# A change to a kernel

A Trainium2 kernel in raw Bass. Each change is traced through the code before it is run; then its result is given, and at the end why.

## The inputs

From the reference program:

~~~python
kernel_name = 'mk_recurrent_d2_jaxref_r8_9a9610'
~~~

The reference program's inputs, by name, type and shape:

~~~text
L0_attn_x: float32 [8, 512, 128]
L0_attn_W_dq: float32 [64, 128]
L0_attn_W_uq: float32 [128, 64]
L0_attn_W_dkv: float32 [64, 128]
L0_attn_W_uk: float32 [128, 64]
L0_attn_W_uv: float32 [128, 64]
L0_attn_W_o: float32 [128, 128]
L0_ffn_w1: float32 [8, 128, 64]
L0_ffn_b1: float32 [8, 64]
L0_ffn_w2: float32 [8, 64, 128]
L0_ffn_b2: float32 [8, 128]
L0_ffn_centroids: float32 [8, 128]
L0_ffn_w_route: float32 [8, 128]
L1_attn_Wk: float32 [64, 128]
L1_attn_bk: float32 [64]
L1_attn_Wv: float32 [128, 128]
L1_attn_bv: float32 [128]
L1_attn_Wq: float32 [64, 128]
L1_attn_bq: float32 [64]
L1_attn_gamma: float32 [128]
L1_attn_beta: float32 [128]
L1_ffn_weight: float32 [128, 128]
~~~

## The kernel

This version passes the check below. Parts that the changes do not touch are left out, as marked.

~~~python
from contextlib import ExitStack
import concourse.bass as bass
from concourse import mybir
ALU = mybir.AluOpType
ACT = mybir.ActivationFunctionType
F32 = mybir.dt.float32
BF16 = mybir.dt.bfloat16
AX_X = mybir.AxisListType.X
P = 128
HEADS, HD = 16, 8
EXPERTS, HID = 8, 64
DS = 64
VK = 128 + DS
LR = 0.01
LN_EPS = 1e-5
NORM_EPS = 1e-12
NEG = -1e30
PARTS = 3
QUAD = 32
STACK_DMAS, WRITE_DMAS = 6, 6
# ... lines 21 to 26 stand in the diff
UNITS = 10
ONES = 1 + 0x3F80 / 2 ** 23
LEVELS = 7
SQ = 32
IN_SQUARE = 4
A_PIECES = ("xnt", "q", "k", "logits", "gt", "m_rows0", "h0", "h1", "h2", "h3", "v", "gb0", "gb1", "gb2", "gb3", "m_rows1", "out")
C0_PIECES = ("c_xn2t", "c_kt", "c_vk", "c_gram", "lev_a1", "lev_a2", "lev_a3", "lev_a4", "lev_a5", "lev_a6",
             "lev_d1", "lev_d2", "lev_d3", "lev_d4", "lev_d5", "c_u0", "c_u1", "c_u2", "c_u3", "c_r1", "c_r2", "c_r3", "c_y0", "c_y1", "c_y2")
# ... lines 35 to 71 left out
PLAN_SECOND = ("load_x", "ln1_stats", "ln1_rstd", "ln1_norm", "xnt", "q", "k", "stacks0", "stacks1")
PLAN_NEXT = ("rn", "logits", "gates", "gate_norm", "gt", "h0", "h1", "h2", "h3", "gelu", "v", "m_parts0", "m_rows0", "m_parts1")
PLAN_OLDER = ("c_u3", "c_y3", "c_out")
PLAN_CURRENT = ("gb0", "gb1", "gb2", "gb3", "out", "pv0", "pv1", "pv2", "yt", "x1", "m_rows1", "zero_state")
SEQUENCES = 8
class SecondLayer:
    TILES3, TILES2 = 10, 5
    def __init__(self, tiles3, tiles2, vk, squares, small, banks):
# ... lines 80 to 83 left out
        self.diag, self.inv_sq, self.invT_sq, self.a_sq = (squares4[:, n, :].rearrange("p (i c) -> p i c", c=SQ) for n in range(4))
# ... lines 85 to 91 left out
class Seq:
    def __init__(self, c):
        self.c, self.parity = c, c % 2
    def count(self, per, k):
        return self.c * per + k
def head_of(grp, hh):
    return FH * (grp // FILLS) + FILLS * hh + grp % FILLS
def iteration(second, nxt, cur, prev, older, plan=PLAN):
    for step in range(1 + max(at[0] for at in plan)):
        for u in range(UNITS):
            if step < GROUPS:
                yield "unit", (cur, nxt, step, u)
            for name in plan.get((step, u), []):
# ... lines 105 to 110 left out
                of = second if name in PLAN_SECOND else nxt if name in PLAN_NEXT else \
                    cur if name in PLAN_CURRENT or name.startswith("last:") else older if name in PLAN_OLDER else prev
                name = name.removeprefix("last:").removeprefix("prev:")
                if of is not None:
                    yield name, (of, step) if name in ("pv0", "pv1") else (of, step - 1) if name in ("pv2", "yt") else (of,)
# ... lines 116 to 125 left out
def numbers(pieces, last_apart=False):
    table, count = {}, [0, 0]
    for piece, at in schedule():
        if piece in pieces:
            own = int(last_apart and at[0].c == SEQUENCES - 1)
            table[at[0].c, piece] = count[own]
            count[own] += 1
# ... lines 133 to 135 left out
def after(eng, sem, value):
    if value > 0:
        eng.wait_ge(sem, value)
def two_layers(nc, x_in, W_dq, W_uq, W_dkv, W_uk, W_uv, W_o, w1_in, b1_in, w2_in, b2_in, cent_in, route_in,
               Wk_in, bk_in, Wv_in, bv_in, Wq_in, bq_in, gamma_in, beta_in, sign_in, out):
    SEQS, TOK, D = x_in.shape
    NT = TOK // P
# ... lines 143 to 146 left out
    with ExitStack() as ctx:
        def sb(name, shape, dt=F32):
            return ctx.enter_context(nc.sbuf_tensor(name, shape, dt))
# ... lines 150 to 153 left out
        ps_s = psum("ps_s", [P, 2, 512])
        ps_e = psum("ps_e", [P, 2, 512])
# ... lines 156 to 160 left out
        identb = sb("identb", [P, P], BF16)
        negmask = sb("negmask", [P, P], BF16)
        eye_sq = sb("eye_sq", [P, SQ])
        low_sq = sb("low_sq", [P, SQ])
        up_sq = sb("up_sq", [P, IN_SQUARE, SQ])
        strict = sb("strict", [P, P])
        pick = sb("pick", [MAXROW, NC, P], BF16)
# ... lines 168 to 173 stand in the diff
        uqT = sb("uqT", [QL, P])
        oT = sb("oT", [P, P])
        wqeT = sb("wqeT", [P, P])
        keffT = sb("keffT", [KVL, P])
        veff = sb("veff", [KVL, P])
        w_q = sb("w_q", [P, P])
        w_k = sb("w_k", [P, P])
# ... lines 181 to 192 left out
        b2p = sb("b2p", [MAXROW, PARTS, P], BF16)
# ... lines 194 to 204 left out
        qst = [sb(f"qst{p}", [P, HEADS, TOK], BF16) for p in range(2)]
        kst = [sb(f"kst{p}", [P, HEADS, TOK], BF16) for p in range(2)]
        vaug = sb("vaug", [P, NT, HEADS, 32])
# ... lines 208 to 212 left out
        xnT = [sb(f"xnT{p}", [P, TOK]) for p in range(2)]
# ... lines 214 to 216 left out
        parts = [sb(n, [P, PARTS, TOK], BF16) for n in ("qparts", "kparts")]
        rest = [xn[:, :, :].rearrange("p i d -> p (i d)"), sb("krest", [P, TOK])[:, :]]
# ... lines 219 to 229 left out
        gparts = sb("gparts", [P, NT, PARTS, QUAD], BF16)
        gT = sb("gT", [MAXROW, TOK], BF16)
        hid = sb("hid", [P, NC, TOK])
        tG = sb("tG", [P, TOK])
        cand = sb("cand", [P, NT, HEADS, 3])
        nm = sb("nm", [P, NT, HALF_HEADS])
        nmrest = sb("nmrest", [P, NT, HALF_HEADS])
        mparts = sb("mparts", [P, NT, PARTS, 32], BF16)
        mrow = sb("mrow", [PARTS * 32, TOK], BF16)
        prob = sb("prob", [P, UNITS, 512])
        yT = sb("yT", [P, TOK])
# ... lines 241 to 245 left out
        body = SecondLayer([tile3(sb(f"second{n}", [P, TOK])[:, :]) for n in range(SecondLayer.TILES3)],
                           [sb(f"second_flat{n}", [P, TOK])[:, :] for n in range(SecondLayer.TILES2)],
                           sb("vk", [P, NT, VK])[:, :, :], [sb(n, [P, P])[:, :] for n in ("rhs", "u_sb", "state")], small,
                           (ps_c0[:, :], ps_c1[:, :]))
        done = [t[:, 2 * n:2 * n + 2, :].bitcast(F32) for t in (qst[0], kst[0]) for n in range(HEADS // 2)]
        small = [[None, sb(f"last_{n}", shape)] for n, shape in (
            ("stats", [P, NT, 6]), ("mv", [P, NT, 2]), ("vare", [P, 2, NT]), ("rstd", [P, 2, NT]))]
        last = SecondLayer([t.rearrange("p a (x d) -> p (a x) d", d=P) for t in done[:SecondLayer.TILES3]],
                           [t.rearrange("p a c -> p (a c)") for t in done[SecondLayer.TILES3:SecondLayer.TILES3 + SecondLayer.TILES2]],
                           parts[0][:, :, :].rearrange("p r q -> p (r q)").bitcast(F32).rearrange("p (i d) -> p i d", i=NT),
                           [rest[1][:, P * n:P * n + P] for n in range(3)], small, (ps_s[:, 0, :], ps_s[:, 1, :]))
# ... lines 257 to 263 stand in the diff
        s_filled s_emptied e_filled e_emptied
        stats0 stats1 mv0 mv1 var0 var1 rstd0 rstd1 norm0 norm1 norm2
        ss_ready ssm_ready rn_ready hi_ready mid_ready parts_ready
        cos_ready top_ready keep_ready dlt_ready ex_ready gm_ready gsum_ready grec_ready gate_ready
        ghi_ready grest_ready gmid_ready gparts_ready gelu_ready tg_ready
        nm_ready mhi_ready mrest_ready mmid_ready mparts_ready
        rden_ready attg_ready x1_ready y3_filled early_ready sy_ready
        diag_ready dtmp_ready inv1_ready invt_ready pair_ready blocks_ready turned_ready tf_ready syg_ready out_ready""".split()
        S = {n: sem(n) for n in names}
        second_names = """c0_filled c0_emptied c1_filled c1_emptied stats1 mv1 var1 rstd1 norm1 norm2
        diag_ready dtmp_ready inv1_ready invt_ready pair_ready blocks_ready turned_ready tf_ready syg_ready out_ready stored""".split()
        body.S = S
        last.S = {n: sem("last_" + n) for n in second_names}
# ... lines 277 to 281 left out
        def half(t, lv, a):
            return t[:, :, :].rearrange("p i (n a w) -> p i n a w", a=2, w=1 << lv)[:, :, :, a, :]
        def half_bank(bank, lv, a):
            return bank[:, :].rearrange("p (i n a w) -> p i n a w", i=NT, a=2, w=1 << lv)[:, :, :, a, :]
        def bcast(ap, axis, n):
            ap = ap.unsqueeze(axis)
            shape = list(ap.shape)
            shape[axis] = n
            return ap.to_broadcast(shape)
        def run(pieces):
            for name, at in schedule():
                if name in pieces:
                    pieces[name](*at)
# ... lines 295 to 300 left out
        loads = [
            (w2s[:, :, :], w2_in.rearrange("(c a) f d -> (a f) c d", a=2))] + [
            (b2f[QUAD * r:QUAD * r + PARTS * EXPERTS, :], bcast(b2_in, 0, PARTS)) for r in range(PARTS)] + [
# ... lines 304 to 313 left out
        def _(sp):
            sp.dma_start(xn[:, :, :], x_view[0]).then_inc(S["x_loaded"], 16)
            for dst, src in q_loads:
                sp.dma_start(dst, src).then_inc(S["q_loaded"], 16)
            for dst, src in k_loads:
                sp.dma_start(dst, src).then_inc(S["k_loaded"], 16)
            sp.dma_start(att[:, :, :], x_view[1]).then_inc(S["second_loaded"], 16)
            sp.dma_start(w1s[:, :, :], w1_in.rearrange("e d f -> d e f")).then_inc(S["expert_loaded"], 16)
            sp.wait_ge(S["small_zeroed"], 1)
            for dst, src in zero_loads + loads:
                sp.dma_start(dst, src).then_inc(S["loaded"], 16)
            def dram(view, b):
                return view[b.c]
            def load_residual(b):
                after(sp, S["x1_ready"], b.count(1, 0))
                sp.dma_start(x_res[:, :, :], dram(x_view, b)).then_inc(S["res_loaded"], 16)
            def load_x(b):
# ... lines 331 to 337 stand in the diff
                for r, ready in enumerate(("hi_ready", "mid_ready", "parts_ready")):
                    for t in tensors:
                        sp.wait_ge(S[ready], b.count(2, t + 1))
                        to = (q_scratch[b.parity][:, r], k_scratch[b.parity][r])[t]
                        sp.dma_start(to.rearrange("d h q -> h d q"), parts[t][:, r, :]).then_inc(S["scratch_written"], 16)
            def load_stacks(b, half):
                heads = slice(HALF_HEADS * half, HALF_HEADS * (half + 1))
                span = slice(HALF_HEADS * TOK * half, HALF_HEADS * TOK * (half + 1))
                loaded = S[f"stack_loaded{half}_{b.parity}"]
                after(sp, S["e_filled"], b.count(GROUPS * UNITS, GROUPS * UNITS * (half - 3) // 2))
                sp.wait_ge(S["scratch_written"], 16 * b.count(WRITE_DMAS, WRITE_DMAS))
# ... lines 349 to 360 stand in the diff
                sp.dma_start(max_scratch, mrow[:, :]).then_inc(S["mscratch_written"], 16)
                sp.wait_ge(S["mscratch_written"], b.count(32, 16 * half + 16))
# ... lines 363 to 368 stand in the diff
                sp.wait_ge(S["ones_ready"], 1)
                for p in range(2):
                    sp.dma_start(kst[p][PAIRS:SROWS, :, :], bcast(ones_bf[:, :], 1, HEADS)).then_inc(S["ones_loaded"], 16)
            def c_out(b):
                r, o = second_layer(b)
                if b.c == SEQS - 1:
                    return store_last(b, slice(NT - 1, NT), 2)
                sp.wait_ge(r.S["out_ready"], o.count(1, 1))
                sp.dma_start(dram(out_view, b), r.out_sb[:, :, :]).then_inc(r.S["stored"], 16)
            def store_last(b, tiles, n):
                sp.wait_ge(last.S["out_ready"], n)
                sp.dma_start(dram(out_view, b)[:, tiles, :], last.out_sb[:, tiles, :]).then_inc(last.S["stored"], 16)
            run({"gb0": load_residual, "load_x": load_x, "q": lambda b: write_parts(b, 0), "k": lambda b: write_parts(b, 1),
                     "stacks0": lambda b: load_stacks(b, 0), "stacks1": lambda b: load_stacks(b, 1),
                     "m_rows0": lambda b: m_rows(b, 0), "m_rows1": lambda b: m_rows(b, 1), "late_loads": load_late, "c_out": c_out,
                     "early_out": lambda b: store_last(b, slice(0, NT - 1), 1)})
            sp.wait_ge(body.S["stored"], 16 * (SEQS - 1))
            sp.wait_ge(last.S["stored"], 32)
        @block.gpsimd
        def _(pool):
            g = nc.gpsimd
            steps = [0]
            def chain(ins):
                steps[0] += 1
                ins.then_inc(S["mask_step"], 1)
                pool.wait_ge(S["mask_step"], steps[0])
# ... lines 395 to 397 left out
            g.tensor_copy(identb[:, :], ident[:, :]).then_inc(S["const_ready"], 1)
# ... lines 399 to 401 left out
            g.memset(halfpow[:, :, :], -0.5).then_inc(S["small_zeroed"], 1)
            chain(g.memset(body.state, 0.0))
            chain(g.memset(ones_row[:, :], 1.0))
            g.memset(ones_bf[:, :], 1.0).then_inc(S["ones_ready"], 1)
            def constants():
                chain(g.memset(negmask[:, :], 0.0))
                chain(g.affine_select(out=negmask[:, :], in_=negmask[:, :], compare_op=ALU.is_ge, fill=NEG, base=0,
                                      pattern=[[-1, P]], channel_multiplier=1))
                for n, t in enumerate((wkT[:, 0:DS], wqT[:, 0:DS])):
                    g.memset(t, 0.0).then_inc(S["const_ready"], 1)
                    pool.wait_ge(S["const_ready"], n + 2)
# ... lines 413 to 415 left out
                g.memset(gT[:, :], 0.0).then_inc(S["const_ready"], 1)
# ... lines 417 to 420 left out
            def masks():
                chain(g.memset(vaug[:, :, :, :], 0.0))
                for odd in range(FILLS):
                    chain(g.memset(vaug[:, :, odd:HEADS:FILLS, FW * odd + HD:FW * odd + HD + 1], 1.0))
                chain(g.memset(pick[:, :, :], 0.0))
                for r in range(PARTS):
                    chain(g.affine_select(out=pick[:, :, :].rearrange("p c (a f) -> p c a f", a=2),
                                          in_=pick[:, :, :].rearrange("p c (a f) -> p c a f", a=2),
                                          compare_op=ALU.not_equal, fill=1.0, base=-EXPERTS * r,
# ... lines 430 to 435 stand in the diff
                full = body.hn
                low = full[:, 0, :].rearrange("p (n a) -> p n a", a=2)[:, :, 0]
                chain(g.memset(full[:, :, :], 0.0))
                chain(g.memset(low, 1.0))
                chain(g.affine_select(out=low, in_=low, compare_op=ALU.is_equal, fill=0.0, base=-1,
                                      pattern=[[-2, P // 2]], channel_multiplier=1))
                for n in range(P // SQ):
                    sq = slice(SQ * n, SQ * n + SQ)
# ... lines 444 to 455 left out
                for n in range(P // SQ):
                    sq = slice(SQ * n, SQ * n + SQ)
# ... lines 458 to 487 left out
            def token_norms(b):
# ... lines 489 to 491 left out
                after(pool, S["norm1"], NT * (b.c - 1))
                after(pool, S["cos_ready"], b.count(1, 0))
                g.tensor_tensor(rn[:, :], ssm[:, :], halfpow[:, 0, :], ALU.pow).then_inc(S["rn_ready"], 1)
            def gates(b):
                pool.wait_ge(S["gate_ready"], b.count(1, 1))
                def rows(n):
                    return gparts[:, :, :, EXPERTS * n:EXPERTS * (n + 1)]
                g.tensor_copy(rows(0), bcast(gate[:, :, :], 2, PARTS)).then_inc(S["ghi_ready"], 1)
# ... lines 500 to 502 left out
                g.tensor_copy(rows(1), bcast(grest[:, :, :], 2, PARTS)).then_inc(S["gmid_ready"], 1)
                pool.wait_ge(S["gmid_ready"], b.count(1, 1))
                g.tensor_tensor(rows(2), bcast(grest[:, :, :], 2, PARTS), rows(1), ALU.subtract).then_inc(S["gparts_ready"], 1)
            def m_parts(b, half):
                H = HALF_HEADS
                pool.wait_ge(S["nm_ready"], b.count(2, half + 1))
                if half:
# ... lines 510 to 513 left out
                pool.wait_ge(S["mhi_ready"], b.count(2, half + 1))
                g.tensor_tensor(nmrest[:, :, :], nm[:, :, :], mparts[:, :, 0, 0:H], ALU.subtract).then_inc(S["mrest_ready"], 1)
                pool.wait_ge(S["mrest_ready"], b.count(2, half + 1))
                g.tensor_copy(mparts[:, :, 1, 0:H], nmrest[:, :, :]).then_inc(S["mmid_ready"], 1)
                pool.wait_ge(S["mmid_ready"], b.count(2, half + 1))
# ... lines 519 to 529 left out
            def c_gram(b):
                r, o = second_layer(b)
                pool.wait_ge(r.S["diag_ready"], o.count(P // SQ, P // SQ))
                g.tensor_tensor(r.a_sq, r.diag, bcast(low_sq[:, :], 1, NT), ALU.mult).then_inc(r.S["dtmp_ready"], 1)
                pool.wait_ge(r.S["dtmp_ready"], o.count(1, 1))
                g.tensor_tensor(r.inv_sq, bcast(eye_sq[:, :], 1, NT), r.a_sq, ALU.subtract).then_inc(r.S["inv1_ready"], 1)
                g.tensor_tensor(r.pair_up[:, 0, :, :], r.diag, bcast(up_sq[:, 0, :], 1, NT), ALU.mult).then_inc(r.S["pair_ready"], 1)
# ... lines 537 to 539 left out
            def c_out(b):
# ... lines 541 to 550 left out
                g.tensor_tensor(r.out_sb[:, :, :], x1[b.parity][:, :, :], r.syg[:, :, :], ALU.add).then_inc(r.S["out_ready"], 1)
            def c_ffn(b):
# ... lines 553 to 559 left out
                g.tensor_tensor(last.out_sb[:, :, :], x1[b.parity][:, :, :], last.syg[:, :, :], ALU.add).then_inc(S["early_ready"], 1)
# ... lines 561 to 571 left out
        def _(pe):
            mm, tr = nc.tensor.matmul, nc.tensor.transpose
            pe.wait_ge(S["const_ready"], 1)
            done = [0]
            def prep(ins):
                done[0] += 1
                ins.then_inc(S["prep_pe"], 1)
            def ready(n):
                pe.wait_ge(S["prep_out"], n)
            def before_maxima():
                pe.wait_ge(S["const_ready"], 4)
                keep_busy(8)
            def keep_busy(n):
                for _ in range(n):
                    mm(ps_e[:, 1, :].rearrange("p (a c) -> p a c", c=P), identb[:, :], bcast(identb[:, :], 1, 4), start=True, stop=True,
                       skip_group_check=True)
# ... lines 588 to 603 left out
            def prepare():
                pe.wait_ge(S["loaded"], LOADED)
# ... lines 606 to 609 left out
                pe.wait_ge(S["expert_loaded"], 16)
# ... lines 611 to 624 left out
            def settle():
                pe.wait_ge(S["masks_ready"], 2)
                pe.wait_ge(S["ones_loaded"], 32)
# ... lines 628 to 636 left out
            def tok(i):
                return slice(i * P, (i + 1) * P)
            def xnt(b):
                a_fill(b, "xnt")
                pe.wait_ge(S["norm0"], b.count(NT, NT))
                for i in range(NT):
                    last = tr(ps_a[:, tok(i)], x_tile(b)[:, i, :], ident[:, :])
# ... lines 644 to 646 left out
            def qk(b, n):
                bank = ps_a
                if b.c == 0 and n == 1:
                    bank = ps_v
# ... lines 651 to 653 left out
                mm(bank[:, :], (w_q, w_k)[n][:, :], xnT[b.parity][:, :], start=True, stop=True).then_inc(S["a_filled"], 1)
                if b.c == 0 and n == 1:
                    keep_busy(3)
            def v(b):
# ... lines 658 to 660 left out
                for i in range(NT):
                    last = mm(ps_a[:, tok(i)], xnT[b.parity][:, tok(i)], w_v[:, :], start=True, stop=True)
                last.then_inc(S["a_filled"], 1)
            def logits(b):
# ... lines 665 to 667 left out
                for i in range(NT):
                    last = mm(ps_a[:, 16 * i:16 * i + 16], xnT[b.parity][:, tok(i)], rwT[:, :], start=True, stop=True)
                last.then_inc(S["a_filled"], 1)
            def gt(b):
                a_fill(b, "gt")
                pe.wait_ge(S["gparts_ready"], b.count(1, 1))
                for i in range(NT):
                    last = tr(ps_a[:, :].bitcast(BF16)[0:MAXROW, tok(i)],
                              gparts[:, i, :, :].rearrange("p r e -> p (r e)"), identb[:, :])
                last.then_inc(S["a_filled"], 1)
            def h(b, c):
                a_fill(b, f"h{c}")
                mm(ps_a[:, :], w1s[:, 2 * c:2 * c + 2, :].rearrange("p e f -> p (e f)"), xnT[b.parity][:, :], start=True, stop=True)\
# ... lines 681 to 683 left out
            def gb(b, c):
                a_fill(b, f"gb{c}")
                mm(ps_a[:, :], pick[:, c, :], gT[:, :], start=True, stop=True).then_inc(S["a_filled"], 1)
            def out_piece(b):
                a_fill(b, "out")
                pe.wait_ge(S["b2_ready"], PARTS)
                for i in range(NT):
                    for c in range(NC):
                        mm(ps_a[:, tok(i)], hid[:, c, tok(i)], w2s[:, c, :], start=(i == 0 and c == 0), stop=False,
                           skip_group_check=True)
                    last = mm(ps_a[:, tok(i)], gT[:, tok(i)], b2s[:, :], start=False, stop=True, skip_group_check=True)
                last.then_inc(S["a_filled"], 1)
            def m_rows(b, half):
                a_fill(b, f"m_rows{half}")
                pe.wait_ge(S["mparts_ready"], b.count(2, half + 1))
                for i in range(NT):
                    last = tr(ps_a[:, :].bitcast(BF16)[0:PARTS * 32, tok(i)],
                              mparts[:, i, :, :].rearrange("p r h -> p (r h)"), identb[:, :])
                last.then_inc(S["a_filled"], 1)
            def unit(cur, nxt, grp, u):
                if nxt is not None:
                    s_unit(nxt, grp, u)
                if cur is not None:
                    e_unit(cur, grp, u)
                else:
                    keep_busy(1)
            def e_unit(b, grp, u):
                q, k = qst[b.parity], kst[b.parity]
                bank = u % 2
                after(pe, S["e_emptied"], b.count(GROUPS * UNITS, UNITS * grp + u - 1))
                if grp % 2 == 0 and u == 0:
# ... lines 715 to 745 stand in the diff
                if piece == 0:
                    after(pe, S["v_emptied"], b.count(2 * FILLS, 2 * (grp // FILLS)))
                    if grp == 0:
                        pe.wait_ge(S["v_ready"], b.count(1, 1))
                        pe.wait_ge(S["a_emptied"], A_NUMBER[b.c, "v"] + 1)
                pe.wait_ge(S["e_emptied"], b.count(GROUPS * UNITS, UNITS * grp + (4, 8, 10)[piece]))
                for j, u0, at in (((0, 0, 0),), ((1, 4, 0), (3, 4, 384)), ((2, 8, 0),))[piece]:
                    for hh in range(GH):
                        u, o = (u0 + hh, at) if j != 2 else (u0 + hh // 2, 256 * (hh % 2))
                        last = mm(ps_v[32 * hh:32 * hh + 32, P * j:TOK], vaug[:, j, head_of(grp, hh), :],
                                  prob[:, u, o:o + TOK - P * j], start=(j == 0 and grp % FILLS == 0),
                                  stop=(j == 2 and grp % FILLS == FILLS - 1), skip_group_check=True)
                last.then_inc(S["pv_used"], 1)
            def yt(b, grp):
                if grp % FILLS < FILLS - 1:
                    return
                pe.wait_ge(S["v_emptied"], b.count(2 * FILLS, 2 * (grp // FILLS) + 1))
                for i in range(NT):
                    last = tr(ps_v[:, tok(i)], yT[:, tok(i)], ident[:, :])
                last.then_inc(S["yt_filled"], 1)
            def c_xn2t(b):
# ... lines 767 to 769 left out
                for i in range(NT):
                    last = tr(r.ps_c0[:, tok(i)], r.xn2[:, i, :], ident[:, :])
                last.then_inc(r.S["c0_filled"], 1)
            def c_ht(b):
# ... lines 774 to 776 left out
                for i in range(NT):
                    last = tr(r.ps_c1[:, tok(i)], r.hn[:, i, :], ident[:, :])
                last.then_inc(r.S["c1_filled"], 1)
            def c_kt(b):
# ... lines 781 to 783 left out
                mm(r.ps_c0[:, :], wkT[:, :], r.hT[:, :], start=True, stop=True).then_inc(r.S["c0_filled"], 1)
            def c_qt(b):
                r, o = second_layer(b)
                c1_fill(b, "c_qt")
                mm(r.ps_c1[:, :], wqT[:, :], r.hT[:, :], start=True, stop=True).then_inc(r.S["c1_filled"], 1)
            def c_vk(b):
                r, o = second_layer(b)
                for bank, fill, filled, n in ((r.ps_c0, c0_fill, "c0_filled", "c_vk"), (r.ps_c1, c1_fill, "c1_filled", "c_vk")):
                    fill(b, n)
                    for m in range(2):
                        i = m if bank is r.ps_c0 else 2 + m
                        last = mm(bank[:, VK * m:VK * (m + 1)], r.hT[:, tok(i)], wvk[:, :], start=True, stop=True)
                    last.then_inc(r.S[filled], 1)
            def c_gram(b):
                r, o = second_layer(b)
                c0_fill(b, "c_gram")
                for i in range(NT):
                    last = mm(r.ps_c0[:, tok(i)], r.kT[:, tok(i)], r.kT[:, tok(i)], start=True, stop=True)
                last.then_inc(r.S["c0_filled"], 1)
                c1_fill(b, "c_gram")
                for i in range(NT):
                    last = mm(r.ps_c1[:, tok(i)], r.kT[:, tok(i)], r.qT[:, tok(i)], start=True, stop=True)
                last.then_inc(r.S["c1_filled"], 1)
            def squares(bank, lhsT, rhs, at):
                for i in range(NT):
                    for row, col in at:
                        last = mm(bank[SQ * col:SQ * col + SQ, SQ * i:SQ * i + SQ], lhsT(row, col, i), rhs[SQ * row:SQ * row + SQ, i, :],
                                  start=True, stop=True, skip_group_check=True)
# ... lines 812 to 815 left out
            H = 2 * SQ
            def lev_a(b, lv):
# ... lines 818 to 827 left out
                else:
                    pe.wait_ge(r.S["blocks_ready"], blocks_moved(b))
                    pe.wait_ge(r.S["turned_ready"], o.count(P // SQ, P // SQ))
                    for i in range(NT):
                        last = mm(r.ps_c0[H:P, H * i:H * i + H], r.gram[0:H, i, H:P], r.inv_lo[0:H, i, :], start=True, stop=True,
                                  skip_group_check=True)
# ... lines 834 to 837 left out
            def lev_d(b, lv):
# ... lines 839 to 851 left out
                else:
                    for i in range(NT):
                        last = mm(r.ps_c1[0:H, H * i:H * i + H], r.a_hi[H:P, i, :], r.invT[H:P, i, H:P], start=True, stop=True,
                                  skip_group_check=True)
# ... lines 856 to 868 left out
            def c_r(b, c):
                r, o = second_layer(b)
                c0_fill(b, f"c_r{c}")
                mm(r.ps_c0[:, 0:P], r.kT[:, tok(c)], r.state[:, :], start=True, stop=True).then_inc(r.S["c0_filled"], 1)
# ... lines 873 to 882 left out
            def c_y(b, c):
# ... lines 884 to 887 left out
                if c < NT - 1:
                    mm(r.ps_c0[:, 0:P], r.vk[:, c, VK - P:VK], r.u_sb[:, :], start=True, stop=True).then_inc(r.S["c0_filled"], 1)
# ... lines 890 to 911 left out
        def _(act):
# ... lines 913 to 917 left out
            def prep(n, dst, src, scale=None):
                act.wait_ge(S["prep_pe"], n)
                (copy(dst, src) if scale is None else nc.scalar.mul(dst, src, scale)).then_inc(S["prep_out"], 1)
# ... lines 921 to 929 left out
            def prepare():
                act.wait_ge(S["loaded"], LOADED)
                act.wait_ge(S["route_loaded"], 16)
                act.wait_ge(S["cent_rn_ready"], 1)
                nc.scalar.mul(rw[0:EXPERTS, :], nat["cent"][:, :], cent_rn[:, 1:2]).then_inc(S["prep_out"], 1)
                prep(6, vecT[:, :], ps_c0[:, 0:NC + 4])
                act.wait_ge(S["prep_out"], 7)
                nc.scalar.mul(bq_lr[:, :], vecT[:, NC + 3:NC + 4], LR).then_inc(S["prep_out"], 1)
                prep(7, rwT[:, :], ps_c1[:, 0:2 * EXPERTS])
            def prepare2():
                act.wait_ge(S["const_ready"], 4)
# ... lines 941 to 944 left out
                af(sgT[:, :], ps_c1[:, P:2 * P], ACT.Sign).then_inc(S["prep_sign"], 1)
                act.wait_ge(S["prep_sign"], 1)
                nc.scalar.mul(sgT[:, :], sgT[:, :], 0.5).then_inc(S["prep_out"], 1)
# ... lines 948 to 961 left out
            def xnt(b):
                a_full(b, "xnt")
                copy(xnT[b.parity][:, :], ps_a[:, :]).then_inc(S["a_emptied"], 1)
# ... lines 965 to 972 left out
            def v(b):
# ... lines 974 to 978 left out
                copy(vaug[:, :, 0:HEADS:FILLS, 0:HD], by_turn[:, :, :, 0, :]).then_inc(S["v_ready"], 1)
                copy(vaug[:, :, 1:HEADS:FILLS, FW:FW + HD], by_turn[:, :, :, 1, :]).then_inc(S["a_emptied"], 1)
# ... lines 981 to 983 left out
            def gt(b):
                a_full(b, "gt")
                copy(gT[:, :], ps_a[:, :].bitcast(BF16)[0:MAXROW, 0:TOK]).then_inc(S["a_emptied"], 1)
# ... lines 987 to 996 left out
            def m_rows(b, half):
                a_full(b, f"m_rows{half}")
                after(act, S["mscratch_written"], b.count(32, 16 * half))
                copy(mrow[:, :], ps_a[:, :].bitcast(BF16)[0:PARTS * 32, 0:TOK]).then_inc(S["a_emptied"], 1)
            def unit(cur, nxt, grp, u):
                if cur is None:
                    return
                act.wait_ge(S["e_filled"], cur.count(GROUPS * UNITS, UNITS * grp + u + 1))
                if u in (0, 4, 8):
                    after(act, S["pv_used"], cur.count(3 * GROUPS, 3 * (grp - 1) + u // 4 + 1))
                af(prob[:, u, :], ps_e[:, u % 2, :], ACT.Exp).then_inc(S["e_emptied"], 1)
            def pv(b, grp):
                if grp != FILLS - 1:
                    return
                act.wait_ge(S["pv_used"], b.count(3 * GROUPS, 3 * grp + 3))
# ... lines 1012 to 1028 left out
            def c_gram(b):
                r, o = second_layer(b)
                c0_full(b, "c_gram")
                for n in range(P // SQ):
                    sq = slice(SQ * n, SQ * n + SQ)
                    nc.scalar.mul(r.diag[sq, :, :], r.ps_c0[sq, :].rearrange("p (i d) -> p i d", i=NT)[:, :, sq], LR).then_inc(r.S["diag_ready"], 1)
# ... lines 1035 to 1070 left out
        def _(dve):
            vec = nc.vector
            def prepare():
                dve.wait_ge(S["loaded"], LOADED)
                vec.tensor_scalar(w2s[:, :, :], w2s[:, :, :], 0.5, None, ALU.mult).then_inc(S["prep_out2"], 1)
                vec.tensor_scalar(b2r[:, 0, :], b2f[:, :], 0.5, None, ALU.mult).then_inc(S["prep_out2"], 1)
                dve.wait_ge(S["prep_out2"], 2)
                vec.tensor_copy(b2p[:, 0, :], b2r[:, 0, :]).then_inc(S["prep_out2"], 1)
                dve.wait_ge(S["prep_out2"], 3)
                vec.tensor_tensor(b2r[:, 1, :], b2r[:, 0, :], b2p[:, 0, :], ALU.subtract).then_inc(S["prep_out2"], 1)
                dve.wait_ge(S["prep_out2"], 4)
                vec.tensor_copy(b2p[:, 1, :], b2r[:, 1, :]).then_inc(S["prep_out2"], 1)
                dve.wait_ge(S["prep_out2"], 5)
                vec.tensor_tensor(b2p[:, 2, :], b2r[:, 1, :], b2p[:, 1, :], ALU.subtract).then_inc(S["prep_out2"], 1)
                dve.wait_ge(S["prep_out2"], 6)
                for r in range(PARTS):
                    vec.tensor_copy(b2s[QUAD * r:QUAD * (r + 1), :], b2p[QUAD * r:QUAD * (r + 1), r, :]).then_inc(S["b2_ready"], 1)
            def before_maxima():
                dve.wait_ge(S["const_ready"], 4)
            def settle():
                dve.wait_ge(S["masks_ready"], 2)
                dve.wait_ge(S["prep_out"], PREP_OUT)
# ... lines 1093 to 1127 left out
            def split_rest(b, n):
                dve.wait_ge(S["hi_ready"], b.count(2, n + 1))
                after(dve, S["parts_ready"], b.count(2, 0))
                bank = ps_v if b.c == 0 and n == 1 else ps_a
                vec.tensor_tensor(rest[n], bank[:, :], parts[n][:, 0, :], ALU.subtract).then_inc(S["a_emptied"], 1)
# ... lines 1133 to 1137 left out
            def logits(b):
# ... lines 1139 to 1141 left out
                vec.tensor_tensor(coss[:, :, :], lg[:, :, 0:EXPERTS], bcast(rn[:, :], 2, EXPERTS), ALU.mult).then_inc(S["cos_ready"], 1)
# ... lines 1143 to 1153 left out
            def gate_norm(b):
# ... lines 1155 to 1162 left out
                vec.tensor_tensor(gate[:, :, :], gm[:, :, :], bcast(grec[:, :], 2, EXPERTS), ALU.mult).then_inc(S["gate_ready"], 1)
# ... lines 1164 to 1172 left out
            def unit(cur, nxt, mgrp, u):
                if nxt is None:
                    return
                i, keys, hds = S_UNIT[u]
# ... lines 1177 to 1183 left out
            def m_parts(b, half):
                dve.wait_ge(S["s_emptied"], b.count(GROUPS * UNITS, GROUPS * UNITS * (half + 1) // 2))
# ... lines 1186 to 1188 left out
            def pv(b, grp):
                if grp == GROUPS - 1:
                    dve.wait_ge(S["pv_used"], b.count(3 * GROUPS, 3 * grp + 3))
                    vec.tensor_copy(yT[:, :], ps_v[:, :]).then_inc(S["v_emptied"], 1)
            def yt(b, grp):
# ... lines 1194 to 1204 left out
                vec.tensor_tensor(att[:, :, w * fill:w * (fill + 1)].rearrange("p i (h d) -> p i h d", h=FH), y[:, :, :, 0:HD],
                                  bcast(rden[:, :, :], 3, HD), ALU.mult).then_inc(S["v_emptied"], 1)
# ... lines 1207 to 1225 left out
            def lev_d(b, lv):
                r, o = second_layer(b)
                H = P // 2
                def bank(t, rows, width):
                    return t[rows, 0:NT * width].rearrange("p (i c) -> p i c", c=width)
                if lv <= IN_SQUARE:
                    c0_full(b, f"lev_d{lv}")
                    vec.tensor_tensor(r.inv_sq, r.inv_sq, bank(r.ps_c0, slice(0, P), SQ), ALU.subtract).then_inc(r.S["c0_emptied"], 1)
                    dve.wait_ge(r.S["c0_emptied"], C0_NUMBER[b.c, f"lev_d{lv}"] + 1)
                    squares_turned(r)
                elif lv == IN_SQUARE + 1:
                    c0_full(b, f"lev_d{lv}")
                    rows = slice(SQ, 2 * SQ)
                    vec.tensor_scalar(r.inv_lo[rows, :, 0:SQ], bank(r.ps_c0, rows, SQ), -1.0, None, ALU.mult).then_inc(r.S["c0_emptied"], 1)
                    c1_full(b, f"lev_d{lv}")
                    rows = slice(0, SQ)
                    vec.tensor_scalar(r.invT[rows, :, SQ:2 * SQ], bank(r.ps_c1, rows, SQ), -1.0, None, ALU.mult).then_inc(r.S["invt_ready"], 1)
                    rows = slice(H, H + SQ)
                    vec.tensor_scalar(r.invT[rows, :, H + SQ:P], bank(r.ps_c1, rows, SQ), -1.0, None, ALU.mult).then_inc(r.S["c1_emptied"], 1)
                else:
                    c1_full(b, f"lev_d{lv}")
                    vec.tensor_scalar(r.invT[0:H, :, H:P], bank(r.ps_c1, slice(0, H), H), -1.0, None, ALU.mult).then_inc(r.S["c1_emptied"], 1)
# ... lines 1248 to 1263 left out
            def x1_piece(b):
# ... lines 1265 to 1271 left out
                vec.tensor_tensor(x1[b.parity][:, :, :], x_res[:, :, :], att[:, :, :], ALU.add).then_inc(S["x1_ready"], 1)
# ... lines 1273 to 1312 left out
S_UNIT = [(i, (P * i, P * i + P), (0, 1, 2, 3)) for i in range(4)] + [
# ... lines 1314 to 1337 left out
~~~

## The check

Each version is built for the chip and then run in the instruction-level simulator with its race detector on. The run must end, and the outputs must be finite and agree with the reference within bounds. A version can fail by a data race, a semaphore race, a deadlock, NaN or inf, wrong values, a read of memory that it has not written, or a refusal by the build. The simulator fills memory that was never written with NaN and refuses most reads of bytes that still belong to an earlier tile.

## Change 1, to the kernel above

~~~diff
--- before.py
+++ after.py
@@ -21,6 +21,9 @@
 PAIRS = PARTS * PARTS * HD
 MAXROW = 96
 SROWS = PAIRS + PARTS
+MROWS = 128 - SROWS
+EVEN = 48
+FIRST_WIDE = 2
 HALF_HEADS = 8
 GROUPS, GH = 4, 4
 FILLS, FH, FW = 2, 8, 16
@@ -168,6 +171,7 @@
         halfpow = sb("halfpow", [P, 2, 4])
         ones_row = sb("ones_row", [1, P])
         ones_bf = sb("ones_bf", [PARTS, TOK], BF16)
+        zeros_bf = sb("zeros_bf", [PARTS, TOK], BF16)
         nat = {n: sb("nat_" + n, s) for n, s in (
             ("dq", [QL, P]), ("uq", [P, QL]), ("dkv", [KVL, P]), ("uk", [P, KVL]), ("uv", [P, KVL]), ("o", [P, P]),
             ("wk", [DS, P]), ("wv", [P, P]), ("wq", [DS, P]), ("sg", [P, P]), ("cent", [EXPERTS, P]))}
@@ -257,7 +261,7 @@
         max_scratch = nc.dram_tensor("max_scratch", (PARTS * 32, TOK), BF16).ap()
         q_scratch = nc.dram_tensor("q_scratch", (2, HD, PARTS, HEADS, TOK), BF16).ap()
         k_scratch = nc.dram_tensor("k_scratch", (2, PARTS, HD, HEADS, TOK), BF16).ap()
-        names = """expert_loaded const_ready mask_step loaded ones_ready ones_loaded prep_pe prep_out prep_out2 prep_sign small_zeroed b2_ready
+        names = """expert_loaded pads_loaded0 pads_loaded1 zeros_ready const_ready mask_step loaded ones_ready ones_loaded prep_pe prep_out prep_out2 prep_sign small_zeroed b2_ready
         q_loaded k_loaded cent_loaded route_loaded second_loaded late_loaded cent_ss_ready cent_rn_ready masks_ready
         x_loaded res_loaded scratch_written stack_loaded0_0 stack_loaded1_0 stack_loaded0_1 stack_loaded1_1 mscratch_written mrow_loaded stored
         a_filled a_emptied c0_filled c0_emptied c1_filled c1_emptied pv_used yt_filled v_emptied v_ready
@@ -331,7 +335,7 @@
                 sp.wait_ge(S["parts_ready"], b.count(2, -1))
                 sp.dma_start(xn[:, :, :], dram(x_view, b)).then_inc(S["x_loaded"], 16)
             def write_parts(b, n):
-                after(sp, S[f"stack_loaded1_{b.parity}"], 16 * STACK_DMAS * (b.c // 2))
+                after(sp, S[f"stack_loaded1_{b.parity}"], 16 * (STACK_DMAS * (b.c // 2) + max(b.c // FIRST_WIDE - 1, 0)))
                 if b.c == 0 and n == 0:
                     return
                 tensors = (0, 1) if b.c == 0 else (n,)
@@ -349,12 +353,21 @@
                 q_rows = q_scratch[b.parity].rearrange("d r h q -> (d r) (h q)")[:, span]
                 k_rows = k_scratch[b.parity].rearrange("s d h q -> (s d) (h q)")[:, span]
                 n3 = PARTS * HD
+                if b.c >= FIRST_WIDE:
+                    sp.wait_ge(S["zeros_ready"], 1)
+                    sp.dma_start(qst[b.parity][PAIRS:SROWS, heads, :], bcast(zeros_bf[:, :], 1, HALF_HEADS)).then_inc(loaded, 16)
                 for s in range(PARTS):
                     sp.dma_start(qst[b.parity][n3 * s:n3 * s + n3, heads, :].rearrange("p h q -> p (h q)"), q_rows,
                                  max_dma_last_dim=1024).then_inc(loaded, 16)
                 for r in range(PARTS):
                     sp.dma_start(kst[b.parity][r:PAIRS:PARTS, heads, :].rearrange("p h q -> p (h q)"), k_rows,
                                  max_dma_last_dim=1024).then_inc(loaded, 16)
+            def load_pads(p):
+                few = MROWS - EVEN
+                for st, of in ((qst[p], identb), (kst[p], negmask)):
+                    for rows in (slice(few, MROWS), slice(0, few)):
+                        sp.dma_start(st[SROWS + rows.start:SROWS + rows.stop, :, :].rearrange("p h (i c) -> p (h i) c", c=P),
+                                     bcast(of[rows, :], 1, HEADS * NT)).then_inc(S[f"pads_loaded{p}"], 16)
             def m_rows(b, half):
                 sp.wait_ge(S["a_emptied"], A_NUMBER[b.c, f"m_rows{half}"] + 1)
                 after(sp, S["mrow_loaded"], b.count(32, 16 * half))
@@ -363,6 +376,8 @@
                 sp.dma_start(qst[b.parity][PAIRS:SROWS, HALF_HEADS * half:HALF_HEADS * (half + 1), :].rearrange("r h q -> r (h q)"),
                              max_scratch.rearrange("(r h) q -> r h q", r=PARTS)[:, 0:HALF_HEADS, :].rearrange("r h q -> r (h q)"),
                              max_dma_last_dim=4096).then_inc(S["mrow_loaded"], 16)
+                if half and b.c < 2:
+                    load_pads(b.parity)
             def load_late():
                 for dst, src in late_loads:
                     sp.dma_start(dst, src).then_inc(S["late_loaded"], 16)
@@ -430,6 +445,7 @@
                                           pattern=[[-2, NC], [-1, 2], [0, HID]], channel_multiplier=1))
                 pool.sem_inc(S["masks_ready"], 1)
             def masks2():
+                g.memset(zeros_bf[:, :], 0.0).then_inc(S["zeros_ready"], 1)
                 chain(g.memset(strict[:, :], 1.0))
                 chain(g.affine_select(out=strict[:, :], in_=strict[:, :], compare_op=ALU.is_gt, fill=0.0, base=0,
                                       pattern=[[1, P]], channel_multiplier=-1))
@@ -715,31 +731,42 @@
                     pe.wait_ge(S["mrow_loaded"], b.count(32, 8 * grp + 16))
                 todo = [(u, 0, 0)] if u < 4 else [(u - 4, 1, 0), (u - 4, 3, 384)] if u < 8 else \
                     [(2 * (u - 8), 2, 0), (2 * (u - 8) + 1, 2, 256)]
+                masked = MROWS if b.c >= FIRST_WIDE else 0
                 if u < 4:
-                    diag = ps_e[:, bank, 0:P].rearrange("p (a c) -> p a c", a=1)
+                    diag = ps_e[:, bank, masked:P].rearrange("p (a c) -> p a c", a=1)
                 else:
                     step = 384 if u < 8 else 256
-                    diag = ps_e[:, bank, :].rearrange("p (a c) -> p a c", c=P)[:, 0:step // P + 1:step // P, :]
-                mm(diag, negmask[:, :], bcast(identb[:, :], 1, len(todo)), start=True, stop=False, skip_group_check=True)
+                    diag = ps_e[:, bank, :].rearrange("p (a c) -> p a c", c=P)[:, 0:step // P + 1:step // P, masked:P]
+                mm(diag, negmask[:, :], bcast(identb[:, masked:P], 1, len(todo)), start=True, stop=False, skip_group_check=True)
                 for hh, j, at in todo:
                     hd = head_of(grp, hh)
-                    last = mm(ps_e[:, bank, at:at + TOK - P * j], k[0:SROWS, hd, tok(j)], q[0:SROWS, hd, P * j:TOK],
-                              start=False, stop=True, skip_group_check=True)
+                    if masked:
+                        last = mm(ps_e[:, bank, at:at + P], k[:, hd, tok(j)], q[:, hd, tok(j)],
+                                  start=False, stop=True, skip_group_check=True)
+                    own = P if masked else 0
+                    if P * j + own < TOK:
+                        last = mm(ps_e[:, bank, at + own:at + TOK - P * j], k[0:SROWS, hd, tok(j)], q[0:SROWS, hd, P * j + own:TOK],
+                                  start=False, stop=True, skip_group_check=True)
                 last.then_inc(S["e_filled"], 1)
             def s_unit(b, grp, u):
                 q, k = qst[b.parity], kst[b.parity]
                 bank = u % 2
                 after(pe, S["s_emptied"], b.count(GROUPS * UNITS, UNITS * grp + u - 1))
                 if grp % 2 == 0 and u == 0:
-                    pe.wait_ge(S[f"stack_loaded{grp // 2}_{b.parity}"], 16 * STACK_DMAS * (b.c // 2 + 1))
+                    pe.wait_ge(S[f"stack_loaded{grp // 2}_{b.parity}"], 16 * (STACK_DMAS * (b.c // 2 + 1) + b.c // FIRST_WIDE))
                 i, keys, hds = S_UNIT[u]
+                wide = b.c >= FIRST_WIDE
+                if b.c in (FIRST_WIDE, FIRST_WIDE + 1) and grp == 0 and u == 0:
+                    pe.wait_ge(S[f"pads_loaded{b.parity}"], 64)
+                rows, masked = (P, MROWS) if wide and u < NT else (PAIRS, 0)
                 for n, hh in enumerate(hds):
                     w = keys[1] - keys[0]
                     hd = head_of(grp, hh)
-                    last = mm(ps_s[:, bank, w * n:w * (n + 1)], q[0:PAIRS, hd, tok(i)], k[0:PAIRS, hd, keys[0]:keys[1]],
+                    last = mm(ps_s[:, bank, w * n:w * (n + 1)], q[0:rows, hd, tok(i)], k[0:rows, hd, keys[0]:keys[1]],
                               start=(n == 0), stop=True, skip_group_check=True)
                 if u < NT:
-                    last = mm(ps_s[:, bank, :].rearrange("p (a c) -> p a c", a=GH), identb[:, :], bcast(negmask[:, :], 1, GH),
+                    last = mm(ps_s[:, bank, :].rearrange("p (a c) -> p a c", a=GH)[:, :, masked:P], identb[:, :],
+                              bcast(negmask[:, masked:P], 1, GH),
                               start=False, stop=True, skip_group_check=True)
                 last.then_inc(S["s_filled"], 1)
             def pv(b, grp, piece):
~~~

### Trace

1. Hunks in order.
- Constants: `MROWS = 128 - SROWS`, `EVEN = 48`, `FIRST_WIDE = 2`. With PAIRS = 3·3·8 = 72, SROWS = 75, MROWS = 53.
- New SBUF tile `zeros_bf` [3, 512] bf16.
- New semaphores `pads_loaded0`, `pads_loaded1`, `zeros_ready`.
- `write_parts`: a new threshold on `stack_loaded1_p`.
- `load_stacks`: one extra DMA of zeros into qst rows 72..74 for c >= 2. New `load_pads` fills rows 75..127 of qst and kst.
- `m_rows`: calls `load_pads` after half 1 of c = 0 and 1.
- `masks2`: memset of `zeros_bf`.
- `e_unit` and `s_unit`: narrower mask matmuls in ps_e and ps_s, 128-row matmuls on diagonal blocks, new wait values.

2. Semaphore totals. `stack_loaded{half}_{p}` gets 6 DMAs for c = 0 or 1, and 7 for each later c.
- `s_unit` waits for 16·(6·(c//2+1) + c//2). c = 0: 96 = 6·16. c = 2: 16·13 = 6+7. c = 4: 16·20 = 6+7+7. c = 7: 16·27 = 6+7·3. All are full totals.
- `write_parts` waits for what was issued up to c-2. c = 2: 16·6. c = 4: 16·(12+1) = 13 DMAs. c = 6: 16·(18+2) = 20 DMAs. These agree.
- Each wait is a full total, and the next batch on the semaphore follows the consumption of the previous one, so no partial count can satisfy a wait early. The Trainium skill's DMA page demands exactly the full increment.

3. `zeros_bf`. Its writer is `g.memset(zeros_bf[:, :], 0.0).then_inc(S["zeros_ready"], 1)`; its reader waits `sp.wait_ge(S["zeros_ready"], 1)`. The slot of `masks2` in the Pool program is left out. It builds `strict`, a constant, and the wait is first met at `load_stacks` of c = 2, so nothing printed closes a cycle. The destination `[3, 8, 512]` matches `bcast(zeros_bf, 1, 8)`.

4. Does the zero DMA overwrite maxima that e units of c-2 still read? `load_stacks` first waits on `e_filled` >= 40c + 40·(half-3)//2. For c = 2, half 0 that is 20: groups 0 and 1 of sequence 0. `head_of` gives heads 0..7 for those groups, exactly the heads zeroed. Half 1 needs 40, all of sequence 0. PE had waited on `mrow_loaded` before those groups, so the older maxima DMA is ordered too. Closed.

5. Does the later maxima DMA land before or beside the zeros or the s reads? `m_rows(b, half)` waits for `a_emptied` of its piece. That follows `mparts_ready`, then `nm_ready`, and DVE `m_parts` waits for `s_emptied` at 20 or 40 of that sequence. The s units waited for the whole stack total, which includes the zero DMA. So zeros, then s reads, then maxima, all by semaphores. The diagonal s units therefore see q rows 72..74 equal to 0 against ones in kst, which PE has waited for in `settle` (`ones_loaded`, 32). No contribution results.

6. `load_pads` rows. few = 5: slices 5..53 (48 rows) and 0..5. Destinations are partitions 80..127 and 75..79, together all 53. The view is [rows, 64, 128] and the source is `bcast(of[rows, :], 1, 64)`, the same shape. A repeated source is allowed, the destination names each element once, and the leading dimension is the partitions. 48 rows by 64 runs over 16 engines is 192 runs each; 5 rows use 5 engines at 64 each, far below 65,535. Two rows slices by two stacks give 4 DMAs = 64, the value waited for.

7. Are `identb` and `negmask` complete when SP reads them? SP reaches this after the maxima of half 1 of sequence 0, which came through Pool's `mparts_ready`. Pool wrote `negmask` through `chain`, which waits for each step, and PE waited for `const_ready` >= 4 before the maxima. Ordered.

8. Are the pads written while PE reads the stacks? Sequences 0 and 1 use at most `0:SROWS`, partitions 0..74, and `load_stacks` writes 0..74. The pads are partitions 75..127, disjoint. `ones_loaded` goes to 72..74. Disjoint again.

9. Could the wait for pads hang? `m_rows1` is in PLAN_CURRENT, so pads of parity 0 are issued in the iteration with cur = 0, while s units of c = 2 run with cur = 1. Parity 1 is issued with cur = 1 and used with cur = 2. Each is an iteration ahead. PE waits at grp 0, u 0 of c = 2 and 3, before any wide read; e units of the same sequence come later on PE. No cycle.

10. Mask algebra in `e_unit`, partition = key, column = query. `negmask[q, k]` is NEG where q - k < 0. The pads give sum over r < 53 of negmask[r, key]·ident[r, query] = negmask[query, key] for query < 53, and 0 beyond. The mask matmul now covers queries 53..127. The union is every column once. Products NEG·0 are zero, so no NaN arises.

11. PSUM bits in `e_unit`. The mask matmul with `start=True` clears the bank in all four quadrants and sets columns 53..127 of each block. The wide matmul then overwrites 0..52 and adds at 53..127. The remainder: j = 0 writes columns 128..511 from q 128..511; j = 1 writes 128..383 from q 256..511; j = 3 has 384+128 = 512, skipped; j = 2 writes at+128..at+255 from q 384..511. Widths match, and these columns have clear bits, so they are overwritten. For c < 2, own = 0 restores the old form. `last` is always the final matmul.

12. Mask shapes. u < 4: [128, 1, 75] on both sides. u = 4..7: blocks 0 and 3; u = 8, 9: blocks 0 and 2; [128, 2, 75] against a broadcast of 2. The operand starts 53·2 = 106 bytes into a row, a multiple of the bf16 size, which is what the Trainium skill's SBUF page requires.

13. `s_unit`, partition = query, column = key. Is anything uncovered, since here the pads cut by query and the matmul by key? Pads: all keys for queries < 53. Matmul: keys >= 53 for all queries. The remaining corner is query >= 53 with key < 53, where key < query and no mask is due. Queries < 53 with keys >= 53 get -2e30, finite and below any maximum. The four head blocks of 128 are written first, so the [128, 4, 75] mask adds onto set bits. Off-diagonal units keep `0:PAIRS`.

14. `last` reuses qst[0] and kst[0] across all partitions. Sequence 7 uses parity 1, so pads of parity 0 are last needed by sequence 6. Its e units already read every head of those tiles, so waits that protect partitions 0..74 protect the same instructions' reads of 75..127; the waits themselves are left out.

15. Space: one more KiB per partition. The total cannot be formed from the printed lines. Three more semaphores bring no printed limit near.

16. Weighing. The riskiest new access is the 128-row read of q in `s_unit`, with rows 72..74 rewritten each sequence; the raised `stack_loaded` count closes it, and `pads_loaded` >= 64 closes rows 75..127. What remains open is the unseen slot of `masks2` and the unseen space total. Forecast: the version runs to the end with right values.

Verdict before the run: it passes the check (chance of passing: 87 in 100).

### Result

The version passed the check. It also gave the right result on a Trainium2 chip.

## Why change 1 passed

A near version failed with a semaphore race:

~~~text
SemaphoreRace: PE (I-2008) waits for semaphore $104 zeros_loaded >= 16, which can be met by SP (I-170) (incremented it to 16) and also by SP (I-180) (incremented it to 32): on hardware the wait may pass after either.
~~~

From that version to this one:

~~~diff
--- before.py
+++ after.py
@@ -262,5 +262,5 @@
         q_scratch = nc.dram_tensor("q_scratch", (2, HD, PARTS, HEADS, TOK), BF16).ap()
         k_scratch = nc.dram_tensor("k_scratch", (2, PARTS, HD, HEADS, TOK), BF16).ap()
-        names = """expert_loaded pads_loaded0 pads_loaded1 zeros_ready zeros_loaded const_ready mask_step loaded ones_ready ones_loaded prep_pe prep_out prep_out2 prep_sign small_zeroed b2_ready
+        names = """expert_loaded pads_loaded0 pads_loaded1 zeros_ready const_ready mask_step loaded ones_ready ones_loaded prep_pe prep_out prep_out2 prep_sign small_zeroed b2_ready
         q_loaded k_loaded cent_loaded route_loaded second_loaded late_loaded cent_ss_ready cent_rn_ready masks_ready
         x_loaded res_loaded scratch_written stack_loaded0_0 stack_loaded1_0 stack_loaded0_1 stack_loaded1_1 mscratch_written mrow_loaded stored
@@ -336,5 +336,5 @@
                 sp.dma_start(xn[:, :, :], dram(x_view, b)).then_inc(S["x_loaded"], 16)
             def write_parts(b, n):
-                after(sp, S[f"stack_loaded1_{b.parity}"], 16 * STACK_DMAS * (b.c // 2))
+                after(sp, S[f"stack_loaded1_{b.parity}"], 16 * (STACK_DMAS * (b.c // 2) + max(b.c // FIRST_WIDE - 1, 0)))
                 if b.c == 0 and n == 0:
                     return
@@ -356,5 +356,5 @@
                 if b.c >= FIRST_WIDE:
                     sp.wait_ge(S["zeros_ready"], 1)
-                    sp.dma_start(qst[b.parity][PAIRS:SROWS, heads, :], bcast(zeros_bf[:, :], 1, HALF_HEADS)).then_inc(S["zeros_loaded"], 16)
+                    sp.dma_start(qst[b.parity][PAIRS:SROWS, heads, :], bcast(zeros_bf[:, :], 1, HALF_HEADS)).then_inc(loaded, 16)
                 for s in range(PARTS):
                     sp.dma_start(qst[b.parity][n3 * s:n3 * s + n3, heads, :].rearrange("p h q -> p (h q)"), q_rows,
@@ -754,9 +754,7 @@
                 after(pe, S["s_emptied"], b.count(GROUPS * UNITS, UNITS * grp + u - 1))
                 if grp % 2 == 0 and u == 0:
-                    pe.wait_ge(S[f"stack_loaded{grp // 2}_{b.parity}"], 16 * STACK_DMAS * (b.c // 2 + 1))
+                    pe.wait_ge(S[f"stack_loaded{grp // 2}_{b.parity}"], 16 * (STACK_DMAS * (b.c // 2 + 1) + b.c // FIRST_WIDE))
                 i, keys, hds = S_UNIT[u]
                 wide = b.c >= FIRST_WIDE
-                if wide and grp % 2 == 0 and u == 0:
-                    pe.wait_ge(S["zeros_loaded"], 16 * (2 * (b.c - FIRST_WIDE) + grp // 2 + 1))
                 if b.c in (FIRST_WIDE, FIRST_WIDE + 1) and grp == 0 and u == 0:
                     pe.wait_ge(S[f"pads_loaded{b.parity}"], 64)
~~~

The change could most easily have broken in how PE learns that rows 72..74 of `qst` are zero before its 128-row reads. Here the zero DMA increments `loaded`, which is `S[f"stack_loaded{half}_{b.parity}"]`, one semaphore per half and parity. `s_unit` waits for the whole batch, `16 * (STACK_DMAS * (b.c // 2 + 1) + b.c // FIRST_WIDE)`. For c = 2 that is 208, or 13 DMAs. `write_parts` is raised to match.

The next batch on that semaphore is two sequences later. Its `after(sp, S["e_filled"], ...)` makes SP wait for e units that PE issues after its own stack wait.

The near version put both halves on one `zeros_loaded`. For c = 2, half 0, PE waits for 16. SP's half 1 zero DMA waits for `e_filled` 40, the end of sequence 0, and for `scratch_written` and `zeros_ready`, and none of these orders it after PE's half 0 wait or after the completion of the half 0 zero DMA. The message shows this: I-170 reaches 16, I-180 reaches 32, and either can satisfy I-2008. I-170 and I-180 are likely halves 0 and 1 of c = 2.

The deciding rule is in the message, and the Trainium skill's DMA page agrees: two DMAs in flight on one semaphore can fill each other's count.

The trace in hindsight. Step 2 decided it, with the full totals (96, 208, 320, 432 for c = 0, 2, 4, 7) and the remark that the next batch follows consumption of the previous one. Step 4 supplies the `e_filled` numbers behind that remark, 20 and 40 for c = 2.

Steps 3, 14 and 15 rested partly on left-out lines: the slot of `masks2`, the waits guarding `last`, and the space total. Step 5's link from `mparts_ready` back to `nm_ready` also crosses left-out lines. The pass in the simulator and the right result on the chip settle the `masks2` slot and the space.

To carry over. When a DMA is added to a batch that a consumer waits for, check that every later DMA on its semaphore is ordered after that wait or after the increments that the wait counts. Check too that every threshold on a shared semaphore that comes after the new DMA counts it.
